# A change to a kernel

A Trainium2 kernel in raw Bass. Each change is traced through the code before it is run; then its result is given, and at the end why.

## The inputs

From the reference program:

~~~python
kernel_name = 'mk_decoder_preln_d1_seqx_r4_6592c0'
~~~

The reference program's inputs, by name, type and shape:

~~~text
x: float32 [32, 100, 256]
ctx_1024: float32 [32, 361, 256]
mask_Bx1x1xS2_if1: int32 [32, 1, 1, 361]
L0_attn_wq: float32 [1024, 256]
L0_attn_wk: float32 [1024, 256]
L0_attn_wv: float32 [1024, 256]
L0_attn_wo: float32 [256, 1024]
L0_xattn_Wq: float32 [256, 256]
L0_xattn_bq: float32 [256]
L0_xattn_Wk: float32 [256, 256]
L0_xattn_bk: float32 [256]
L0_xattn_Wv: float32 [256, 256]
L0_xattn_bv: float32 [256]
L0_xattn_Wo: float32 [256, 256]
L0_xattn_bo: float32 [256]
L0_ffn_centroids: float32 [8, 256]
L0_ffn_w1: float32 [8, 256, 1024]
L0_ffn_b1: float32 [8, 1024]
L0_ffn_w2: float32 [8, 1024, 256]
L0_ffn_b2: float32 [8, 256]
L0_ffn_gamma: float32 [8, 256]
L0_ffn_beta: float32 [8, 256]
~~~

## The kernel

This version passes the check below. Parts that the changes do not touch are left out, as marked.

~~~python
from contextlib import ExitStack
import concourse.bass as bass
from concourse import mybir
F32 = mybir.dt.float32
F32R = mybir.dt.float32r
I32 = mybir.dt.int32
U32 = mybir.dt.uint32
ALU = mybir.AluOpType
ACT = mybir.ActivationFunctionType
AX_X = mybir.AxisListType.X
B, S, D = 32, 100, 256
KD = D // 128
# ... lines 13 to 15 left out
QUAD = 4
QUADS = B // QUAD
QT_TOK = QUAD * S
GH = 4
GB = H1 // GH
# ... lines 21 to 24 left out
S2E = S2 + 1
H2, HD2 = 16, 16
KT = [121, 121, 119]
# ... lines 28 to 30 left out
E, F = 8, 1024
NF = F // 128
T = 256
TILES = (B * S + E * (T - 1)) // T
SLOTS = TILES * T
ROWW = D + 1
# ... lines 37 to 41 left out
def constants(nc, c):
    with nc.semaphore("pool_step") as pool_step, nc.Block() as block:
        @block.gpsimd
        def _(pool):
            pool.memset(c.empty[:, 0:D], 0.0).then_inc(pool_step, 1)
            pool.memset(c.empty[:, D:ROWW], NO_TOKEN).then_inc(pool_step, 1)
            pool.memset(c.ident[:], 0.0).then_inc(pool_step, 1)
            pool.memset(c.neg_ident[:], 0.0).then_inc(pool_step, 1)
            pool.memset(c.minus_half[:], -0.5).then_inc(pool_step, 1)
            pool.memset(c.ones_f[:], 1.0).then_inc(pool_step, 1)
            pool.memset(c.before[:], 1.0).then_inc(pool_step, 1)
            pool.memset(c.head_of_8[:], 1.0).then_inc(pool_step, 1)
            pool.wait_ge(pool_step, 8)
            pool.affine_select(out=c.ident[:], in_=c.ident[:], compare_op=ALU.not_equal, fill=1.0, base=0,
                               pattern=[[-1, 128]], channel_multiplier=1).then_inc(pool_step, 1)
            pool.affine_select(out=c.neg_ident[:], in_=c.neg_ident[:], compare_op=ALU.not_equal, fill=-1.0, base=0,
                               pattern=[[-1, 128]], channel_multiplier=1).then_inc(pool_step, 1)
            pool.affine_select(out=c.before[:], in_=c.before[:], compare_op=ALU.is_gt, fill=0.0, base=0,
                               pattern=[[1, S]], channel_multiplier=-1).then_inc(pool_step, 1)
            pool.affine_select(out=c.head_of_8[:], in_=c.head_of_8[:], compare_op=ALU.is_ge, fill=0.0, base=0,
                               pattern=[[-HD2, HG]], channel_multiplier=1).then_inc(pool_step, 1)
            pool.wait_ge(pool_step, 12)
            pool.affine_select(out=c.head_of_8[:], in_=c.head_of_8[:], compare_op=ALU.is_ge, fill=0.0, base=HD2 - 1,
# ... lines 65 to 72 stand in the diff
            dve.tensor_copy(c.ones_r[:], c.ones_f[:])
class Shared:
    pass
def reach(eng, semaphore, value):
    if isinstance(value, int) and value <= 0:
        return
    eng.wait_ge(semaphore, value)
def at_batch(tensor, b, cols):
    if isinstance(b, int):
        return tensor[:, b, cols]
    return tensor[:, bass.ds(b, 1), cols].rearrange("p b d -> p (b d)")
def self_attention(nc, c, x, wqkT, wvT, woT, v_dram, xs):
    with ExitStack() as ctx:
        def sb(name, shape, dt=F32):
            return ctx.enter_context(nc.sbuf_tensor(name, shape, dt))
        def psum(name, shape, dt=F32):
            return ctx.enter_context(nc.psum_tensor(name, shape, dt))
        def sem(name):
            return ctx.enter_context(nc.semaphore(name))
# ... lines 92 to 106 left out
        q_hi = sb("q_hi1", [128, 2, GH * S], F32R)
# ... lines 108 to 122 left out
        pool_passed = sem("pool_passed_a")
# ... lines 124 to 140 left out
        q_hi_ready = sem("q_hi_ready")
# ... lines 142 to 158 left out
        def pair_keys(copy, r, a):
            rows = slice(64 * a, 64 * a + 64)
            out = k_pair[rows, r % 2, 0:GH * 2 * S].rearrange("p (h g j) -> p h g j", h=GH, g=2)[:, :, a, :]
            src = k_t[rows, r // GB, GH * S * (r % GB):GH * S * (r % GB + 1)]
            return copy(out, src.rearrange("p (h j) -> p h j", h=GH))
        def bank(f):
            return ps_s[f] if f < KD else ps_t[f % 2] if f < FQ + 2 else ps_p[f % 2]
# ... lines 166 to 178 left out
        def spread(copy, f, a):
            t, dst = (f - FQ) // 2, (q_t if (f - FQ) % 2 == 0 else k_t)
            src = bank(f)[64 * a:64 * a + 64, 0:QT_TOK].rearrange("p (i s) -> p i s", s=S)
# ... lines 182 to 185 left out
        def turned_part(g, a, odd):
            src = ps_ot[64 * a:64 * a + 64, 0:4 * S].rearrange("p (g w k two) -> p g w k two", g=2, w=2, two=2)
# ... lines 188 to 193 left out
        def _(sp):
# ... lines 195 to 199 left out
            sp.dma_start(xs.rearrange("(k p) d -> p k d", p=128),
                         c.empty[:].unsqueeze(1).to_broadcast([128, SLOTS // 128, ROWW])).then_inc(c.xs_cleared, 16)
# ... lines 202 to 215 left out
        def _(act):
# ... lines 217 to 228 left out
            def leading_bits(q):
                for k in range(KD):
                    act.wait_ge(filled, q * FILLS + (k + 1))
                    act.copy(x_hi[:, k], bank(k)[:, 0:QT_TOK]).then_inc(drained_act, 1)
# ... lines 233 to 235 left out
            def round_operands(q, r):
# ... lines 237 to 239 left out
                act.copy(q_hi[:, r % 2], q_t[:, r // GB, GH * S * (r % GB):GH * S * (r % GB + 1)]
                         ).then_inc(q_hi_ready, 1)
            def quad(q, last):
# ... lines 243 to 247 left out
                for r in range(-1, ROUNDS + TAIL):
                    for f in values_in(r):
# ... lines 250 to 253 left out
                        act.copy(v_tok[0:64, i % 2, 512 * v:512 * (v + 1)], bank(f)[0:64, :]).then_inc(drained_act, 1)
# ... lines 255 to 265 left out
                    for g in in_round(r - 2)[0:1]:
# ... lines 267 to 269 left out
                        for a in range(2):
                            for odd in range(2):
                                src, hi, _ = turned_part(g, a, odd)
                                act.copy(hi, src).then_inc(ot_copied_act, 1)
# ... lines 274 to 282 left out
        def _(pool):
            pool.memset(v_ext[:, :, :, HD1:HD1 + 1], 1.0).then_inc(ones_ready, 1)
            pool.memset(k_pair[:].bitcast(F32), 0.0).then_inc(pairs_cleared, 1)
            def inverse_root(q):
                pool.wait_ge(mv_ready, q * QUAD + QUAD)
                pool.sem_inc(pool_passed, 1)
                pool.tensor_scalar(var_eps[:], mv[:, :, 1], EPS, None, ALU.add).then_inc(eps_added, 1)
# ... lines 290 to 307 left out
        def _(dve):
            def add_stats(q, i):
                dve.bn_stats(stats[:, i], at_batch(c.x, q * QUAD + i, slice(0, D))).then_inc(stats_ready, 1)
            def moments(q):
                dve.wait_ge(stats_ready, q * QUAD + QUAD)
                dve.sem_inc(dve_passed, 1)
                for i in range(QUAD):
                    dve.bn_aggr(mv[:, i], stats[:, i]).then_inc(mv_ready, 1)
            def low_bits(i):
                dve.wait_ge(w_hi_ready, i + 1)
                dve.tensor_tensor(w_lo[:, i], w_stage[:, i % 2], w_hi[:, i].bitcast(F32),
                                  ALU.subtract).then_inc(w_lo_ready, 1)
# ... lines 320 to 324 left out
            def normalize(q, i):
                dve.wait_ge(rstd_ready, q + 1)
                dve.tensor_scalar(xn[:, i], at_batch(c.x, q * QUAD + i, slice(0, D)), mv[:, i, 0:1],
                                  rstd[:, i:i + 1], ALU.subtract, ALU.mult).then_inc(xn_ready, 1)
# ... lines 329 to 335 left out
            def trailing_bits(q):
                for k in range(KD):
                    dve.wait_ge(drained_act, q * FILLS + (k + 1))
                    dve.tensor_tensor(x_lo[:, k], bank(k)[:, 0:QT_TOK], x_hi[:, k].bitcast(F32),
                                      ALU.subtract).then_inc(drained_dve, 1)
# ... lines 341 to 343 left out
            def quad(q, last):
# ... lines 345 to 356 left out
                for r in range(-1, ROUNDS + TAIL):
# ... lines 358 to 364 left out
                    for g in in_round(r - 3)[0:1]:
                        if g == 2 * GB:
                            dve.wait_ge(y_ready, q * QUAD + 2)
                        for a in range(2):
                            dve.wait_ge(ot_copied_act, q * 2 * GQ + (2 * g + 2 * a + 2))
                            for odd in range(2):
                                src, hi, lo = turned_part(g, a, odd)
                                dve.tensor_tensor(lo, src, hi.bitcast(F32), ALU.subtract).then_inc(ot_copied_dve, 1)
                    for f in values_in(r):
# ... lines 374 to 377 left out
                        dve.tensor_copy(v_tok[64:S, i % 2, 512 * v:512 * (v + 1)],
                                        bank(f)[64:S, :]).then_inc(drained_dve, 1)
                    for g in in_round(r - 2):
# ... lines 381 to 386 left out
                        dve.tensor_tensor(o_norm[:, g % 2].rearrange("p (h d) -> p h d", h=GH), o[:, :, 0:HD1],
                                          recip[:, g % 2].unsqueeze(2).to_broadcast([S, GH, HD1]),
                                          ALU.mult).then_inc(o_ready, 1)
# ... lines 390 to 394 left out
                    for g in in_round(r - 3):
                        if last_round_of_pair(r - 3):
# ... lines 397 to 399 left out
                            dve.tensor_tensor(xb, ps_y[i // 2][0:S, D * (i % 2):D * (i % 2 + 1)], xb,
                                              ALU.add).then_inc(x1_ready, 1)
# ... lines 402 to 410 left out
        def _(pe):
# ... lines 412 to 431 left out
            def quad(q, last):
# ... lines 433 to 449 left out
                for r in range(-1, ROUNDS + TAIL):
# ... lines 451 to 454 left out
                    if pair:
                        pe.wait_ge(q_hi_ready, q * ROUNDS + (r + 1))
# ... lines 457 to 520 left out
                    for g in in_round(r - 2):
                        pe.wait_ge(o_ready, q * GQ + (g + 1))
                        if g == 0:
                            reach(pe, x1_ready, q * QUAD)
# ... lines 525 to 534 left out
            quad(0, False)
            with pe.Fori(1, QUADS - 1) as q:
                quad(q, False)
# ... lines 538 to 544 stand in the diff
        def psum(name, shape, dt=F32):
            return ctx.enter_context(nc.psum_tensor(name, shape, dt))
        def sem(name):
            return ctx.enter_context(nc.semaphore(name))
# ... lines 549 to 557 left out
        bq_sb = sb("bq", [128, KD])
        bk_sb = sb("bk", [128, KD])
        bv_sb = sb("bv", [128, KD])
        bo_sb = sb("bo", [S, D])
# ... lines 562 to 564 left out
        mask_b = sb("mask_b", [B, S2E], I32)
        bias_b = sb("bias_b", [B, S2E], F32R)
        c_t = sb("c_t", [128, 2, KD, S2])
        c_hi = sb("c_hi", [128, 2, KD, S2E], F32R)
        c_lo = sb("c_lo", [128, 2, KD, S2E], F32R)
        stats = sb("stats2", [S, 6])
        mv = sb("mv2", [S, 2])
        var_eps = sb("var_eps2", [S, 1])
# ... lines 573 to 582 stand in the diff
        v_ext = sb("v_ext2", [KP, 2, 3, H2, 32])
        row_max = sb("row_max2", [S, 2, H2])
        neg_max = sb("neg_max", [HG, 2, S], F32R)
# ... lines 586 to 597 left out
        pool_passed = sem("pool_passed")
# ... lines 599 to 618 left out
        xt_filled = sem("xt_filled")
        q_filled = sem("q_filled")
        k_filled = sem("k_filled")
# ... lines 622 to 635 stand in the diff
        max_ready = sem("max2_ready")
        shifted_ready = sem("shifted2_ready")
        probs_ready = sem("probs2_ready")
# ... lines 639 to 643 left out
        ot_ready = sem("ot2_ready")
        ot_copied = sem("ot2_copied")
        y_ready = sem("y2_ready")
# ... lines 647 to 653 stand in the diff
            return b + 1 if f in (MT0, V0, V1, V2) else b + 2
        def exists(b, f):
            return not isinstance(b, int) or 0 <= fill_of(b, f) < B
        def bank(p, f):
            return ps_p[(FILLS * p + f) % 2]
        def emptied(eng, b, f):
            n = fill_of(b, f)
# ... lines 661 to 667 stand in the diff
                eng.wait_ge(mt_copied, n * 2 + (2 if f == MT1 else 1))
            else:
                eng.wait_ge(v_copied, n * 3 + {V0: 1, V1: 2, V2: 3}[f])
# ... lines 671 to 680 left out
        def more(b, ahead):
            return not isinstance(b, int) or b + ahead < B
        block = ctx.enter_context(nc.Block())
        @block.sync
        def _(sp):
            for dst, src in ((wk_st, wk), (wv_st, wv), (wq_sb, wq), (wo_sb, wo)):
                sp.dma_start(dst[:], src.rearrange("(k p) n -> p k n", p=128)).then_inc(w_loaded, 16)
            sp.dma_start(bq_sb[:], bq).then_inc(w_loaded, 16)
            sp.dma_start(bk_sb[:], bk).then_inc(w_loaded, 16)
            sp.dma_start(bv_sb[:], bv).then_inc(w_loaded, 16)
            sp.dma_start(bo_sb[:], bo.rearrange("(o n) -> o n", o=1).to_broadcast([S, D])).then_inc(w_loaded, 16)
            def context(b, p):
                reach(sp, c_lo_ready, b - 1)
                src = ctxT[row(b)].rearrange("o (k p) s -> p (o k) s", p=128) if not isinstance(b, int) else (
                    ctxT[b].rearrange("(k p) s -> p k s", p=128))
# ... lines 696 to 701 stand in the diff
            sp.dma_start(mask_b[:, 0:S2], mask).then_inc(mask_b_loaded, 16)
            sp.wait_ge(bias_ready, 1)
# ... lines 704 to 736 stand in the diff
            over_batches(sp, step)
        @block.gpsimd
        def _(pool):
            pool.memset(mask_t[:], 0).then_inc(mask_cleared, 1)
            pool.memset(mask_b[:], 1).then_inc(mask_cleared, 1)
            pool.memset(c_hi[:, :, :, S2:S2E].bitcast(F32), 0.0).then_inc(pad_ready, 1)
            pool.memset(c_lo[:, :, :, S2:S2E].bitcast(F32), 0.0).then_inc(pad_ready, 1)
            pool.wait_ge(pad_ready, 2)
            pool.memset(q2[96:98].bitcast(F32), 1.0).then_inc(pad_ready, 1)
            pool.wait_ge(pad_ready, 3)
            pool.memset(k2[96:98].bitcast(F32), 1.0).then_inc(pad_ready, 1)
# ... lines 748 to 750 left out
            pool.tensor_scalar(bias_b[:], mask_b[:], 0.0, NEG, ALU.is_equal, ALU.mult).then_inc(bias_ready, 1)
# ... lines 752 to 758 left out
            def split_context(b, p):
                pool.wait_ge(ctx_loaded[p], (b - p) * 8 + 16)
                reach(pool, v_filled, (b - 2) * 3 + 3)
                reach(pool, k_filled, (b - 2) * 2 + 2)
                pool.sem_inc(pool_passed, 1)
                pool.tensor_copy(c_hi[:, p, :, 0:S2], c_t[:, p]).then_inc(c_hi_ready, 1)
                pool.wait_ge(c_hi_ready, b + 1)
                pool.tensor_tensor(c_lo[:, p, :, 0:S2], c_t[:, p], c_hi[:, p, :, 0:S2].bitcast(F32),
                                   ALU.subtract).then_inc(c_lo_ready, 1)
            def inverse_root(b):
                pool.wait_ge(mv_ready, b + 1)
                pool.sem_inc(pool_passed, 1)
                pool.tensor_scalar(var_eps[:], mv[:, 1:2], EPS, None, ALU.add).then_inc(eps_added, 1)
                pool.wait_ge(eps_added, b + 1)
                pool.tensor_tensor(rstd[:], var_eps[:], c.minus_half[0:S, 0:1], ALU.pow).then_inc(rstd_ready, 1)
            def add_output_bias(b):
                pool.wait_ge(xn_ready, b + 1)
# ... lines 776 to 797 stand in the diff
                col = key_live[:, :, b:b + 1] if isinstance(b, int) else key_live[:, :, bass.ds(b, 1)]
                pool.tensor_copy(v_ext[:, p, :, :, HD2:HD2 + 1].rearrange("p k h o -> p k (h o)"),
# ... lines 800 to 816 stand in the diff
                    live(b + 1, 1 - p)
                    add_output_bias(b + 1)
                if more(b, 3):
# ... lines 820 to 822 left out
        def _(act):
# ... lines 824 to 826 left out
            def x_turned(b, pp):
                act.wait_ge(xt_filled, b + 1)
                reach(act, q_filled, b)
# ... lines 830 to 844 stand in the diff
                f = (V0, V1, V2)[kt]
                act.wait_ge(v_filled, b * 3 + (kt + 1))
                if kt == 0:
                    reach(act, pv_ready, (b - 2) * 4 + 4)
                n = KT[kt]
                act.copy(v_ext[0:n, pp, kt, :, 0:HD2],
                         bank(1 - pp, f)[0:n, 0:D].rearrange("p (h d) -> p h d", h=H2)).then_inc(v_copied, 1)
            def maxima(b, p, half):
                f, it = (MT0, 1 - p) if half == 0 else (MT1, p)
                act.wait_ge(mt_filled, b * 2 + (half + 1))
                reach(act, max_placed[half], b * 16)
                act.activation(neg_max[:, half], bank(it, f)[0:HG, 0:S], ACT.Copy, scale=-1.0).then_inc(mt_copied, 1)
                act.wait_ge(mt_copied, b * 2 + (half + 1))
                reach(act, shifted_ready, (b - 2) * 12 + (6 * half + 6))
                act.dma_start(q2[97:98, p, 2 * half:2 * half + 2].rearrange("p u g (a s) -> p (u g a) s", a=2).bitcast(F32),
                              neg_max[:, half].unsqueeze(1).bitcast(F32)).then_inc(max_placed[half], 16)
            def exps(b, u, kt):
                if kt == 0:
                    reach(act, pv_ready, b * 4 + (u - 1))
                i = 3 * u + kt
                act.wait_ge(shifted_ready, b * 12 + (i + 1))
                act.sem_inc(act_passed, 1)
                act.activation(probs[0:KT[kt], u % 2, kt], ps_t[i % 2][0:KT[kt], 0:4 * S], ACT.Exp,
                               scale=HD2 ** -0.5).then_inc(probs_ready, 1)
            def raw_out(b):
                act.wait_ge(pv_ready, b * 4 + 4)
                reach(act, raw_turned, b)
                act.copy(o_raw[:], ps_o[:, 0:4 * S]).then_inc(raw_copied, 1)
            def turned_out(b):
                act.wait_ge(ot_ready, b + 1)
                reach(act, y_ready, b)
                for k in range(KD):
                    ins = act.activation(o_t[:, S * k:S * (k + 1)], ps_f[:, S * k:S * (k + 1)], ACT.Identity,
                                         bias=bv_sb[:, k:k + 1])
# ... lines 879 to 891 left out
            def step(b, p):
# ... lines 893 to 920 left out
                if more(b, 1):
# ... lines 922 to 927 left out
            for half in range(2):
                act.wait_ge(max_placed[half], 16 * B)
        @block.vector
        def _(dve):
            for j, (hi, lo, st) in enumerate(((wk_hi, wk_lo, wk_st), (wv_hi, wv_lo, wv_st))):
                dve.wait_ge(w_hi_ready, j + 1)
                dve.tensor_tensor(lo[:], st[:], hi[:].bitcast(F32), ALU.subtract).then_inc(w_lo_ready, 1)
            def norm_stats(b):
                reach(dve, xn_ready, b)
                dve.bn_stats(stats[:], at_batch(c.x, b, slice(0, D))).then_inc(stats_ready, 1)
                dve.wait_ge(stats_ready, b + 1)
                dve.sem_inc(dve_passed, 1)
                dve.bn_aggr(mv[:], stats[:]).then_inc(mv_ready, 1)
            def normalize(b):
                dve.wait_ge(rstd_ready, b + 1)
                reach(dve, xt_filled, b)
                dve.tensor_scalar(xn[:], at_batch(c.x, b, slice(0, D)), mv[:, 0:1], rstd[:], ALU.subtract,
                                  ALU.mult).then_inc(xn_ready, 1)
            def keys(b, pp, g):
                dve.wait_ge(k_hi_ready, b * 2 + (g + 1))
# ... lines 948 to 953 stand in the diff
                dve.wait_ge(scores_ready, b * H2 + (h + 1))
                dve.sem_inc(dve_passed, 1)
                dve.reduce_max(row_max[:, p, h:h + 1], ps_s[h % 2][0:S, 0:S2], AX_X).then_inc(max_ready, 1)
            def maxima(b, p, first, end):
                for h in range(first, end):
                    maximum(b, p, h)
            def quotients(b):
# ... lines 961 to 964 left out
                dve.tensor_tensor(o_norm[:].rearrange("p (h d) -> p h d", h=H2), o[:, :, 0:HD2],
                                  recip[:].unsqueeze(2).to_broadcast([S, H2, HD2]), ALU.mult).then_inc(o_ready, 1)
            def residual(b):
                dve.wait_ge(y_ready, b + 1)
                dve.wait_ge(bo_added, b + 1)
                xb = at_batch(c.x, b, slice(0, D))
                dve.tensor_tensor(xb, ps_f[0:S, 0:D], xb, ALU.add).then_inc(x2_ready, 1)
            def route_stats(b):
# ... lines 973 to 975 left out
                dve.bn_stats(stats, at_batch(c.x, b, slice(0, D)))
            dve.wait_ge(w_lo_ready, 2)
            norm_stats(0)
            normalize(0)
# ... lines 980 to 988 stand in the diff
            def step(b, p):
                first = isinstance(b, int) and b == 0
                nxt = more(b, 1)
                if nxt:
                    maxima(b + 1, 1 - p, 0, 2)
                if more(b, 3):
                    norm_stats(b + 3)
                if nxt:
                    maxima(b + 1, 1 - p, 2, 4)
                if more(b, 2):
                    keys(b + 2, p, 0)
                if nxt:
                    maxima(b + 1, 1 - p, 4, 5)
# ... lines 1002 to 1008 stand in the diff
                    maxima(b + 1, 1 - p, 8, 9)
                if more(b, 3):
                    normalize(b + 3)
                if nxt:
                    maxima(b + 1, 1 - p, 9, 10)
                if not (isinstance(b, int) and b < 2):
                    route_stats(b - 2)
                if nxt:
                    maxima(b + 1, 1 - p, 10, 14)
                if not first:
                    residual(b - 1)
                if nxt:
                    maxima(b + 1, 1 - p, 14, 16)
# ... lines 1022 to 1027 left out
        def _(pe):
# ... lines 1029 to 1032 left out
            def turn_x(b, p):
                bank_free(pe, b, XT)
                pe.wait_ge(xn_ready, fill_of(b, XT) + 1)
                for k in range(KD):
                    ins = pe.transpose(bank(p, XT)[:, S * k:S * (k + 1)], xn[:, 128 * k:128 * (k + 1)],
                                       c.ident[0:S, 0:S])
                ins.then_inc(xt_filled, 1)
            def queries(b, p):
                bank_free(pe, b, Q0)
                pe.wait_ge(xt_copied, fill_of(b, Q0) + 1)
                for g in range(KD):
                    for k in range(KD):
                        ins = pe.matmul(bank(p, Q0)[:, S * g:S * (g + 1)], wq_sb[:, k, 128 * g:128 * (g + 1)],
                                        x_t[:, S * k:S * (k + 1)], start=(k == 0), stop=(k == KD - 1))
                ins.then_inc(q_filled, 1)
            def keys(b, p, g):
# ... lines 1049 to 1051 left out
                for k in range(KD):
                    cols = slice(128 * g, 128 * (g + 1))
# ... lines 1054 to 1056 left out
            def values(b, p, kt):
                f = (V0, V1, V2)[kt]
                bank_free(pe, b, f)
                rows = slice(KT0[kt], KT0[kt] + KT[kt])
# ... lines 1061 to 1064 left out
            def turn_maxima(b, p, half):
# ... lines 1066 to 1068 left out
                pe.wait_ge(max_ready, n * H2 + (HG * half + HG))
                pe.transpose(bank(p, f)[0:HG, 0:S], row_max[:, par, HG * half:HG * (half + 1)],
                             c.ident[0:S, 0:S]).then_inc(mt_filled, 1)
            def scores(b, p, h):
                if h % HG == 0:
                    pe.wait_ge(packed[p][h // HG], (b - p) * (PACKS * 8) + PACKS * 16)
# ... lines 1075 to 1078 left out
            def shifted(b, p, u, kt):
# ... lines 1080 to 1083 left out
                rows = slice(KT0[kt], KT0[kt] + n)
# ... lines 1085 to 1134 left out
            def step(b, p):
                first = isinstance(b, int) and b == 0
                nxt, next2 = more(b, 1), more(b, 2)
# ... lines 1138 to 1210 left out
    def sb(name, shape):
        return ctx.enter_context(nc.sbuf_tensor(name, shape, F32))
# ... lines 1213 to 1229 left out
def route(nc, c, centT, xs, w1, w2, gamma, beta, b1, b2, centroids):
    with ExitStack() as ctx:
        def sb(name, shape, dt=F32):
            return ctx.enter_context(nc.sbuf_tensor(name, shape, dt))
        def psum(name, shape, dt=F32):
            return ctx.enter_context(nc.psum_tensor(name, shape, dt))
        def sem(name):
            return ctx.enter_context(nc.semaphore(name))
        MAXT = (B * S + T - 1) // T
# ... lines 1239 to 1254 left out
        more = sb("more", [S, E, MAXT])
# ... lines 1256 to 1296 left out
        def _(pool):
# ... lines 1298 to 1307 left out
            for q in range(QUADS):
                cols = slice(QUAD * q, QUAD * (q + 1))
# ... lines 1310 to 1361 left out
        def _(dve):
# ... lines 1363 to 1399 left out
            src, step, k = totals, 1, 0
            while step < B:
# ... lines 1402 to 1404 left out
                src, step, k = dst, 2 * step, k + 1
# ... lines 1406 to 1427 left out
def experts(nc, c, xs, w1, w2, out):
    with ExitStack() as ctx:
        def sb(name, shape, dt=F32):
            return ctx.enter_context(nc.sbuf_tensor(name, shape, dt))
        def psum(name, shape, dt=F32):
            return ctx.enter_context(nc.psum_tensor(name, shape, dt))
        def sem(name):
            return ctx.enter_context(nc.semaphore(name))
        NH = T // 128
        HID_ACT, HID_DVE = (0, 2, 4, 6, 7), (1, 3, 5)
        rows = sb("rows", [128, 2, NH, ROWW])
# ... lines 1439 to 1459 left out
        pool_passed = sem("pool_passed4")
# ... lines 1461 to 1492 left out
        def _(sp):
            def load_rows(j, p):
                reach(sp, xf_ready, j - 1)
                reach(sp, token_ready, j - 1)
                src = xs[j * T:(j + 1) * T, :] if isinstance(j, int) else xs[bass.ds(j * T, T), :]
                sp.dma_start(rows[:, p], src.rearrange("(t r) d -> r t d", r=128)).then_inc(rows_loaded[p], 16)
# ... lines 1499 to 1508 left out
        def _(pool):
            def inverse_root(n):
                pool.wait_ge(mv_ready, n * NH + NH)
                pool.sem_inc(pool_passed, 1)
                pool.tensor_scalar(var_eps[:], mv[:, :, 1], EPS, None, ALU.add).then_inc(eps_added, 1)
                pool.wait_ge(eps_added, n + 1)
                pool.tensor_tensor(rstd[:], var_eps[:], c.minus_half[:, 0:NH], ALU.pow).then_inc(rstd_ready, 1)
            def prepare(j, p):
# ... lines 1517 to 1519 left out
                pool.tensor_tensor(xf[:, p], rows[:, p, :, 0:D], feats[:], ALU.add).then_inc(xf_ready, 1)
                inverse_root(j * 2 + 1)
            def finish(j, p):
                for t in range(NH):
                    pool.wait_ge(res_ready, NH * j + (t + 1))
                    pool.sem_inc(pool_passed, 1)
# ... lines 1526 to 1538 left out
        def _(act):
            act.wait_ge(c.tables, 16 * 5)
            def prepare(j, p):
                e = expert_of(act, c, j)
                act.wait_ge(turned, j + 1)
                act.sem_inc(act_passed, 1)
                for k in range(KD):
                    ins = act.activation(h_in[:, p, k], ps_x[:, T * k:T * (k + 1)], ACT.Identity,
                                         bias=c.bet[:, k, bass.ds(e, 1)], scale=c.gam[:, k, bass.ds(e, 1)])
# ... lines 1548 to 1551 left out
            def step(j, p, last):
                e = expert_of(act, c, j)
                for f in HID_ACT:
# ... lines 1555 to 1557 left out
                    act.sem_inc(act_passed, 1)
                    act.activation(hid[:, f], ps_h[f % 4][:, 0:T], ACT.Relu,
                                   bias=c.b1_sb[:, f, bass.ds(e, 1)]).then_inc(hid_act, 1)
# ... lines 1561 to 1564 left out
        def _(dve):
            dve.wait_ge(c.tables, 16 * 5)
            def moments(n, src):
                for t in range(NH):
                    dve.bn_stats(stats[:, t], src[:, t, 0:D]).then_inc(stats_ready, 1)
                dve.wait_ge(stats_ready, n * NH + NH)
                dve.sem_inc(dve_passed, 1)
                for t in range(NH):
                    dve.bn_aggr(mv[:, t], stats[:, t]).then_inc(mv_ready, 1)
            def normalize(n, dst, src, ready):
# ... lines 1575 to 1578 left out
                ins.then_inc(ready, 1)
# ... lines 1580 to 1583 left out
            def again(j, p):
                normalize(j * 2, feats, rows[:, p], feats_ready)
                dve.wait_ge(feats_ready, j + 1)
                dve.sem_inc(dve_passed, 1)
# ... lines 1588 to 1591 left out
            def weigh(j, p):
                e = expert_of(dve, c, j)
                reach(dve, ez_ready, j)
                dve.tensor_tensor(prod[:], feats[:], c.cen[:, bass.ds(e, 1), :].to_broadcast([128, NH, D]),
                                  ALU.mult).then_inc(prod_ready, 1)
                dve.wait_ge(prod_ready, j + 1)
                dve.tensor_reduce(z[:], prod[:], AX_X, ALU.add).then_inc(z_ready, 1)
# ... lines 1599 to 1601 left out
                dve.tensor_copy(token[:, p], rows[:, p, :, D]).then_inc(token_ready, 1)
                dve.wait_ge(ez_ready, j + 1)
                dve.tensor_scalar(ez[:], ez[:], 1.0, None, ALU.add).then_inc(alpha_step, 1)
# ... lines 1605 to 1610 left out
            def step(j, p, last):
# ... lines 1612 to 1628 left out
                for t in range(NH):
                    dve.wait_ge(y_filled, NH * j + (t + 1))
                    dve.tensor_tensor(y[:, t], ps_y[t][:, 0:D], c.b2_sb[:, bass.ds(e, 1), :].rearrange(
                        "p o d -> p (o d)"), ALU.add).then_inc(y_ready, 1)
                for t in range(NH):
                    dve.wait_ge(y_ready, NH * j + (t + 1))
                    dve.scalar_tensor_tensor(out=res[:, p, t], in0=y[:, t], scalar=alpha[:, p, t:t + 1],
                                             in1=xf[:, p, t], op0=ALU.mult, op1=ALU.add).then_inc(res_ready, 1)
            over_tiles(dve, step)
        @block.tensor
        def _(pe):
# ... lines 1640 to 1653 left out
            def step(j, p, last):
                pe.wait_ge(c.w_loaded[p], (j - p) * 16 + 32)
                pe.wait_ge(h_in_ready, j + 1)
                for f in range(NF):
                    if f >= 4:
                        copied(j, f - 4)
                    for k in range(KD):
                        ins = pe.matmul(ps_h[f % 4][:, 0:T], c.w1_sb[:, p, k, 128 * f:128 * (f + 1)], h_in[:, p, k],
                                        start=(k == 0), stop=(k == KD - 1))
                    ins.then_inc(hid_filled, 1)
                reach(pe, y_ready, NH * j)
# ... lines 1665 to 1674 left out
def build(nc, ins, out):
    c = Shared()
    with ExitStack() as ctx:
        def sb(name, shape, dt=F32):
            return ctx.enter_context(nc.sbuf_tensor(name, shape, dt))
        c.x = sb("x_all", [S, B, ROWW])
        c.ident = sb("ident", [128, 128])
        c.neg_ident = sb("neg_ident", [128, 128])
        c.ones_f = sb("ones_f", [128, 128])
        c.ones_r = sb("ones_r", [128, 128], F32R)
# ... lines 1685 to 1691 stand in the diff
        xs = nc.dram_tensor("routed_rows", (SLOTS, ROWW), F32, kind="Internal").ap()
        c.tile_expert = sb("tile_expert", [1, TILES + 1], I32)
        c.empty = sb("empty", [128, ROWW])
        c.xs_cleared = ctx.enter_context(nc.semaphore("xs_cleared"))
# ... lines 1696 to 1702 stand in the diff
            route(nc, c, ins["centT"], xs, ins["w1"], ins["w2"], ins["gamma"], ins["beta"], ins["b1"], ins["b2"],
                  ins["centroids"])
            experts(nc, c, xs, ins["w1"], ins["w2"], out.rearrange("b s d -> (b s) d"))
def kernel(**inputs):
# ... lines 1707 to 1711 left out
    lay = {
        "x": a["x"],
        "wqkT": _np.concatenate([a["L0_attn_wq"].T, a["L0_attn_wk"].T], axis=1),
        "wvT": a["L0_attn_wv"].T,
        "woT": a["L0_attn_wo"].T,
# ... lines 1717 to 1728 stand in the diff
        "centroids": a["L0_ffn_centroids"],
        "w1": a["L0_ffn_w1"],
        "w2": a["L0_ffn_w2"],
        "gamma": a["L0_ffn_gamma"].reshape(E, KD, 128).transpose(2, 1, 0),
        "beta": a["L0_ffn_beta"].reshape(E, KD, 128).transpose(2, 1, 0),
        "b1": a["L0_ffn_b1"].reshape(E, NF, 128).transpose(2, 1, 0),
# ... lines 1735 to 1737 left out
    arrays, ins = {}, {}
    for name, v in lay.items():
        v = _np.ascontiguousarray(v)
        arrays[f"in_{name}"] = v
        ins[name] = nc.dram_tensor(f"in_{name}", v.shape, _mybir.dt.from_np(v.dtype), kind="ExternalInput").ap()
    out = nc.dram_tensor("out_0", (B, S, D), F32, kind="ExternalOutput").ap()
# ... lines 1744 to 1746 left out
~~~

## The check

Each version is built for the chip and then run in the instruction-level simulator with its race detector on. The run must end, and the outputs must be finite and agree with the reference within bounds. A version can fail by a data race, a semaphore race, a deadlock, NaN or inf, wrong values, a read of memory that it has not written, or a refusal by the build. The simulator fills memory that was never written with NaN and refuses most reads of bytes that still belong to an earlier tile.

## Change 1, to the kernel above

~~~diff
--- before.py
+++ after.py
@@ -65,8 +65,6 @@
                                pattern=[[HD2, HG]], channel_multiplier=-1).then_inc(pool_step, 1)
             pool.wait_ge(pool_step, 13)
             pool.tensor_tensor(c.head_of[:], c.head_of_8[:, 0:4], c.head_of_8[:, 4:8], ALU.add).then_inc(pool_step, 1)
-            pool.wait_ge(pool_step, 14)
-            pool.tensor_tensor(c.own[:], c.head_of[:, 0:2], c.head_of[:, 2:4], ALU.add).then_inc(pool_step, 1)
         @block.vector
         def _(dve):
             dve.wait_ge(pool_step, 8)
@@ -538,7 +536,7 @@
             quad(QUADS - 1, True)
 def row(b):
     return b if isinstance(b, int) else bass.ds(b, 1)
-def cross_attention(nc, c, ctxT, mask, maskT, kb_dram, wq, wk, wv, wo, bq, bk, bv, bo):
+def cross_attention(nc, c, ctxT, mask, maskT, kb_dram, kd, qd, wq, wk, wv, wo, bq, bk, bv, bo):
     with ExitStack() as ctx:
         def sb(name, shape, dt=F32):
             return ctx.enter_context(nc.sbuf_tensor(name, shape, dt))
@@ -573,10 +571,7 @@
         rstd = sb("rstd2", [S, 1])
         xn = sb("xn2", [S, D])
         x_t = sb("x_t2", [128, KD * S])
-        q_b = sb("q_b", [128, KD, S])
-        q_hi = sb("q_hi2", [128, KD, S], F32R)
-        q_lo = sb("q_lo2", [128, KD, S])
-        q_st = sb("q_st", [128, 2, 2, KD, 2, S], F32R)
+        q_st = sb("q_st", [128, 2, 2, KD, S], F32R)
         k_st = sb("k_st", [128, 2, 2, KD, S2E], F32R)
         q2 = sb("q2", [98, 2, 4, 2, 2 * S], F32R)
         k2 = sb("k2", [98, 2, 4, 2, S2E], F32R)
@@ -622,14 +617,15 @@
         v_filled = sem("v_filled")
         mt_filled = sem("mt_filled")
         xt_copied = sem("xt_copied")
-        q_copied = sem("q_copied")
         q_hi_ready = sem("q2_hi_ready")
-        q_split = sem("q2_split")
         q_lo_ready = sem("q2_lo_ready")
         k_hi_ready = sem("k2_hi_ready")
         k_lo_ready = sem("k2_lo_ready")
         v_copied = sem("v2_copied")
         mt_copied = sem("mt_copied")
+        q_cleared = sem("q_cleared")
+        k_stored = sem("k_stored")
+        q_stored = sem("q_stored")
         packed = [[sem(f"packed{p}{half}") for half in range(2)] for p in range(2)]
         max_placed = [sem(f"max_placed{half}") for half in range(2)]
         scores_ready = sem("scores2_ready")
@@ -647,7 +643,7 @@
         x2_ready = sem("x2_ready")
         MT1, XT, K0, K1, Q0, V0, MT0, V1, V2 = range(9)
         FILLS = 9
-        PACKS = 13
+        PACKS = 5
         def fill_of(b, f):
             if f == MT1:
                 return b
@@ -661,7 +657,7 @@
             if f == XT:
                 eng.wait_ge(xt_copied, n + 1)
             elif f == Q0:
-                eng.wait_ge(q_copied, n + 1)
+                eng.wait_ge(q_lo_ready, n + 1)
             elif f in (K0, K1):
                 eng.wait_ge(k_lo_ready, n * 2 + (f - K0 + 1))
             elif f in (MT0, MT1):
@@ -696,6 +692,8 @@
                 sp.dma_start(c_t[:, p], src).then_inc(ctx_loaded[p], 16)
             context(0, 0)
             context(1, 1)
+            sp.dma_start(qd.rearrange("p t r g s -> (p t r g s)").rearrange("(r n s) -> r n s", n=16, s=S),
+                         c.empty[:, 0:S].unsqueeze(1).to_broadcast([128, 16, S])).then_inc(q_cleared, 16)
             sp.wait_ge(mask_cleared, 2)
             for kt in range(3):
                 sp.dma_start(mask_t[0:KT[kt], kt, :], maskT[KT0[kt]:KT0[kt] + KT[kt], :]).then_inc(mask_t_loaded, 16)
@@ -704,33 +702,51 @@
             sp.dma_start(kb_dram, bias_b[:].bitcast(F32)).then_inc(bias_stored, 16)
             sp.wait_ge(bias_stored, 16)
             sp.wait_ge(pad_ready, 4)
+            def store(b, p):
+                for half in range(2):
+                    reach(sp, packed[p][half], (b - p) * (PACKS * 8))
+                sp.wait_ge(k_lo_ready, b * 2 + 2)
+                sp.dma_start(kd[p].rearrange("t r n -> r t n"),
+                             k_st[:, p].rearrange("r t g n -> r t (g n)").bitcast(F32)).then_inc(k_stored, 16)
+                sp.wait_ge(q_lo_ready, b + 1)
+                for t in range(2):
+                    for a in range(2):
+                        rows = slice(64 * a, 64 * a + 64)
+                        sp.dma_start(qd[p, t, rows, :, S * a:S * (a + 1)],
+                                     q_st[rows, p, t].bitcast(F32)).then_inc(q_stored, 16)
+                sp.wait_ge(k_stored, b * 16 + 16)
+                sp.wait_ge(q_stored, b * 64 + 64)
             def pack(b, p, half):
                 ready = packed[p][half]
                 reach(sp, shifted_ready, (b - 2) * 12 + (6 * half + 6))
-                sp.wait_ge(q_lo_ready, b + 1)
-                for u in (2 * half, 2 * half + 1):
-                    rows = slice(32 * u, 32 * u + 32)
-                    for at, part in ((0, 0), (32, 0), (64, 1)):
-                        sp.dma_start(q2[at:at + 32, p, u].bitcast(F32),
-                                     q_st[rows, p, part].rearrange("p g a s -> p g (a s)").bitcast(F32)).then_inc(ready, 16)
+                us = slice(2 * half, 2 * half + 2)
+                cols = slice(2 * KD * S2E * half, 2 * KD * S2E * (half + 1))
+                keys = kd[p].rearrange("t (r u) n -> (t r) (u n)", u=4)[:, cols]
+                for at, src in ((0, keys), (64, keys[0:32])):
+                    sp.dma_start(k2[at:at + src.shape[0], p, us].rearrange("p u g n -> p (u g n)").bitcast(F32),
+                                 src).then_inc(ready, 16)
+                cols = slice(2 * KD * 2 * S * half, 2 * KD * 2 * S * (half + 1))
+                queries = qd[p].rearrange("t (r u) g s -> (t r) (u g s)", u=4)[:, cols]
+                for at, src in ((0, queries[0:32]), (32, queries)):
+                    sp.dma_start(q2[at:at + src.shape[0], p, us].rearrange("p u g s -> p (u g s)").bitcast(F32),
+                                 src).then_inc(ready, 16)
                 bias = kb_dram[row(b), :]
                 bias = bias if not isinstance(b, int) else bias.rearrange("(o n) -> o n", o=1)
-                sp.dma_start(k2[96:97, p, 2 * half:2 * half + 2].rearrange("p u g n -> p (u g) n").bitcast(F32),
+                sp.dma_start(k2[96:97, p, us].rearrange("p u g n -> p (u g) n").bitcast(F32),
                              bias.unsqueeze(1).to_broadcast([1, 4, S2E])).then_inc(ready, 16)
-                sp.wait_ge(k_lo_ready, b * 2 + 2)
-                for u in (2 * half, 2 * half + 1):
-                    rows = slice(32 * u, 32 * u + 32)
-                    for at, part in ((0, 0), (32, 1), (64, 0)):
-                        sp.dma_start(k2[at:at + 32, p, u].bitcast(F32), k_st[rows, p, part].bitcast(F32)).then_inc(ready, 16)
             def step(b, p):
                 if more(b, 4):
                     context(b + 4, p)
                 if more(b, 2):
+                    store(b + 2, p)
                     pack(b + 2, p, 0)
                     pack(b + 2, p, 1)
+            sp.wait_ge(q_cleared, 16)
+            store(0, 0)
             pack(0, 0, 0)
             pack(0, 0, 1)
             context(2, 0)
+            store(1, 1)
             pack(1, 1, 0)
             pack(1, 1, 1)
             context(3, 1)
@@ -776,22 +792,6 @@
                 pool.sem_inc(pool_passed, 1)
                 xb = at_batch(c.x, b, slice(0, D))
                 pool.tensor_tensor(xb, xb, bo_sb[:], ALU.add).then_inc(bo_added, 1)
-            def place_queries(b, p):
-                pool.wait_ge(q_copied, b + 1)
-                for half in range(2):
-                    reach(pool, packed[p][half], (b - p) * (PACKS * 8))
-                pool.sem_inc(pool_passed, 1)
-                pool.tensor_copy(q_hi[:], q_b[:]).then_inc(q_hi_ready, 1)
-                pool.wait_ge(q_hi_ready, b + 1)
-                pool.tensor_tensor(q_lo[:], q_b[:], q_hi[:].bitcast(F32), ALU.subtract).then_inc(q_split, 1)
-                pool.sem_inc(pool_passed, 1)
-                for a in range(2):
-                    pool.tensor_scalar(q_st[:, p, 0, :, a, :], q_hi[:].bitcast(F32), c.own[:, a:a + 1], None, ALU.mult)
-                pool.wait_ge(q_split, b + 1)
-                pool.sem_inc(pool_passed, 1)
-                for a in range(2):
-                    ins = pool.tensor_scalar(q_st[:, p, 1, :, a, :], q_lo[:], c.own[:, a:a + 1], None, ALU.mult)
-                ins.then_inc(q_lo_ready, 1)
             def live(b, p):
                 reach(pool, pv_ready, (b - 2) * 4 + 4)
                 pool.sem_inc(pool_passed, 1)
@@ -800,17 +800,13 @@
                                  col.to_broadcast([KP, 3, H2])).then_inc(live_ready, 1)
             inverse_root(0)
             split_context(0, 0)
-            place_queries(0, 0)
             inverse_root(1)
             split_context(1, 1)
-            place_queries(1, 1)
             live(0, 0)
             add_output_bias(0)
             inverse_root(2)
             split_context(2, 0)
             def step(b, p):
-                if more(b, 2):
-                    place_queries(b + 2, p)
                 if more(b, 3):
                     inverse_root(b + 3)
                 if more(b, 1):
@@ -830,15 +826,14 @@
                 act.copy(x_t[:], bank(pp, XT)[:, 0:KD * S]).then_inc(xt_copied, 1)
             def queries(b, pp):
                 act.wait_ge(q_filled, b + 1)
-                reach(act, q_lo_ready, b)
+                reach(act, q_stored, (b - 1) * 64)
                 for g in range(KD):
-                    ins = act.activation(q_b[:, g], bank(pp, Q0)[:, S * g:S * (g + 1)], ACT.Identity,
+                    ins = act.activation(q_st[:, pp, 0, g], bank(pp, Q0)[:, S * g:S * (g + 1)], ACT.Identity,
                                          bias=bq_sb[:, g:g + 1])
-                ins.then_inc(q_copied, 1)
+                ins.then_inc(q_hi_ready, 1)
             def keys(b, pp, g):
                 act.wait_ge(k_filled, b * 2 + (g + 1))
-                for half in range(2):
-                    reach(act, packed[pp][half], (b - pp) * (PACKS * 8))
+                reach(act, k_stored, (b - 1) * 16)
                 act.activation(k_st[:, pp, 0, g], bank(pp, K0 + g)[:, 0:S2E], ACT.Identity,
                                bias=bk_sb[:, g:g + 1]).then_inc(k_hi_ready, 1)
             def values(b, pp, kt):
@@ -948,6 +943,13 @@
                 dve.scalar_tensor_tensor(out=k_st[:, pp, 1, g], in0=bank(pp, K0 + g)[:, 0:S2E],
                                          scalar=bk_sb[:, g:g + 1], in1=k_st[:, pp, 0, g].bitcast(F32),
                                          op0=ALU.add, op1=ALU.subtract).then_inc(k_lo_ready, 1)
+            def queries(b, pp):
+                dve.wait_ge(q_hi_ready, b + 1)
+                for g in range(KD):
+                    ins = dve.scalar_tensor_tensor(out=q_st[:, pp, 1, g], in0=bank(pp, Q0)[:, S * g:S * (g + 1)],
+                                                   scalar=bq_sb[:, g:g + 1], in1=q_st[:, pp, 0, g].bitcast(F32),
+                                                   op0=ALU.add, op1=ALU.subtract)
+                ins.then_inc(q_lo_ready, 1)
             def maximum(b, p, h):
                 if h % HG == 0:
                     reach(dve, mt_filled, (b - 2) * 2 + (h // HG + 1))
@@ -980,9 +982,11 @@
             norm_stats(1)
             keys(0, 0, 0)
             keys(0, 0, 1)
+            queries(0, 0)
             normalize(1)
             keys(1, 1, 0)
             keys(1, 1, 1)
+            queries(1, 1)
             norm_stats(2)
             normalize(2)
             maxima(0, 0, 0, 16)
@@ -1002,7 +1006,11 @@
                 if more(b, 2):
                     keys(b + 2, p, 1)
                 if nxt:
-                    maxima(b + 1, 1 - p, 5, 8)
+                    maxima(b + 1, 1 - p, 5, 6)
+                if more(b, 2):
+                    queries(b + 2, p)
+                if nxt:
+                    maxima(b + 1, 1 - p, 6, 8)
                 if not first:
                     quotients(b - 1)
                 if nxt:
@@ -1685,7 +1693,6 @@
         c.before = sb("before", [S, S])
         c.head_of_8 = sb("head_of_8", [128, HG])
         c.head_of = sb("head_of", [128, 4])
-        c.own = sb("own", [128, 2])
         c.route_stats = sb("route_stats", [S, B, 6])
         c.minus_half = sb("minus_half", [128, B])
         v_dram = nc.dram_tensor("v_rows", (B, S, O1), F32, kind="Internal").ap()
@@ -1696,7 +1703,9 @@
         constants(nc, c)
         self_attention(nc, c, ins["x"], ins["wqkT"], ins["wvT"], ins["woT"], v_dram, xs)
         kb_dram = nc.dram_tensor("key_bias_rows", (B, S2E), F32, kind="Internal").ap()
-        cross_attention(nc, c, ins["contextT"], ins["mask"], ins["maskT"], kb_dram, ins["wq2T"], ins["wk2T"], ins["wv2T"],
+        kd = nc.dram_tensor("packed_keys", (2, 2, 128, KD * S2E), F32, kind="Internal").ap()
+        qd = nc.dram_tensor("packed_queries", (2, 2, 128, KD, 2 * S), F32, kind="Internal").ap()
+        cross_attention(nc, c, ins["contextT"], ins["mask"], ins["maskT"], kb_dram, kd, qd, ins["wq2T"], ins["wk2T"], ins["wv2T"],
                         ins["wo2T"], ins["bq"], ins["bk"], ins["bv"], ins["bo"])
         with ExitStack() as late:
             expert_buffers(nc, c, late)
@@ -1717,12 +1726,12 @@
         "contextT": a["ctx_1024"].transpose(0, 2, 1),
         "mask": a["mask_Bx1x1xS2_if1"].reshape(B, S2),
         "maskT": a["mask_Bx1x1xS2_if1"].reshape(B, S2).T,
-        "wq2T": a["L0_xattn_Wq"].T,
-        "wk2T": a["L0_xattn_Wk"].T,
+        "wq2T": a["L0_xattn_Wq"].T.reshape(D, 2, 4, 2, 16).transpose(0, 1, 3, 4, 2).reshape(D, D),
+        "wk2T": a["L0_xattn_Wk"].T.reshape(D, 2, 4, 2, 16).transpose(0, 1, 3, 4, 2).reshape(D, D),
         "wv2T": a["L0_xattn_Wv"].T.reshape(D, 2, 4, 32).transpose(0, 2, 1, 3).reshape(D, D),
         "wo2T": a["L0_xattn_Wo"].T.reshape(2, 4, 32, D).transpose(1, 0, 2, 3).reshape(D, D),
-        "bq": a["L0_xattn_bq"].reshape(KD, 128).T,
-        "bk": a["L0_xattn_bk"].reshape(KD, 128).T,
+        "bq": a["L0_xattn_bq"].reshape(2, 4, 2, 16).transpose(0, 2, 3, 1).reshape(KD, 128).T,
+        "bk": a["L0_xattn_bk"].reshape(2, 4, 2, 16).transpose(0, 2, 3, 1).reshape(KD, 128).T,
         "bv": a["L0_xattn_bv"].reshape(2, 4, 32).transpose(1, 0, 2).reshape(KD, 128).T,
         "bo": a["L0_xattn_bo"],
         "centT": a["L0_ffn_centroids"].T,
~~~

### Trace

1. Hunks in order.
- `constants`: drops the `c.own` add and its `pool_step` 14 wait.
- `cross_attention` signature: gains `kd`, `qd`.
- Buffers: `q_b`, `q_hi`, `q_lo` go; `q_st` becomes [128,2,2,KD,S].
- Semaphores: `q_copied`, `q_split` go; `q_cleared`, `k_stored`, `q_stored` come.
- `PACKS` 13 to 5; Q0 counts as emptied on `q_lo_ready`.
- SP: a clear of `qd`; new `store`; `pack` reads DRAM.
- Pool: `place_queries` removed.
- ACT: `queries` writes `q_st` hi; `keys` waits on `k_stored`.
- DVE: new `queries`, called in prologue and step.
- `build`: `own` removed, two Internal DRAM tensors added.
- `kernel`: columns of wq, wk and entries of bq, bk permuted.

2. Column permutation. `.reshape(D, 2, 4, 2, 16).transpose(0, 1, 3, 4, 2)` turns (g,u,a,d) into (g,a,d,u), so partition 64a+4d+u of group g holds head (u,g,a), element d. The biases use `transpose(0, 2, 3, 1)`, the same order. Old `pack` took `rows = slice(32 * u, 32 * u + 32)`, row 16a+d. In the new read `"t (r u) n -> (t r) (u n)"` with u=4, r = 16a+d. The row within a 32-block is the same as before.

3. Are the split parts in the right blocks? Old q2: rows 0 hi, 32 hi, 64 lo; old k2: hi, lo, hi. New: `((0, keys), (64, keys[0:32]))` gives k2 0..31 hi, 32..63 lo, 64..95 hi. `((0, queries[0:32]), (32, queries))` gives q2 hi, hi, lo. They agree.

4. Shapes. KT sums to 361, and S2E is S2+1; `k_st[:, p]` is [128,2,2,S2E], stored as [128,2,2·S2E] into `kd[p]` seen as r t n. With S2E=361, `cols` is 1444·half and the destination is 2·2·361=1444 wide. For q: 2·2·2·100=800, destination u g s = 2·2·200=800. Merging (t r) needs t stride = 32 × r stride: 128·KD·S2E = 32·(4·KD·S2E), true; the same holds for `qd`. Later SBUF dimensions step inside a partition, as the Trainium skill demands of DMA operands.

5. Is the zero block for the other head present, now that `own` masking is gone? Store writes `qd[p, t, rows, :, S * a:S * (a + 1)]` from rows 64a..64a+63. Other cells come from the clear: 2·2·128·2·200 = 204800 elements = 128·16·100, all of `qd`, both parities. The source is `c.empty[:, 0:S]`, zeroed over 0:D in `constants`; S=100 stays left of the NO_TOKEN column. SP does `sp.wait_ge(q_cleared, 16)` before `store(0, 0)`. Later stores write only the same diagonal cells, so zeros persist. No cell of either tensor is read unwritten: `kd` is written whole by each store.

6. DRAM ordering. The skill says DMAs on one queue are not ordered, so each edge needs a full-count wait. Write to read: store posts one k DMA (16) and four q DMAs (64), then waits `b * 16 + 16` and `b * 64 + 64`: b=0: 16, 64; b=1: 32, 128; b=31: 512, 2048. Read to next write: `reach(sp, packed[p][half], (b - p) * (PACKS * 8))`. A pack posts 2+2+1 = 5 DMAs, 80. b=2, p=0: 80; b=3, p=1: 80; b=31, p=1: 1200 = 15·80. PE waits `(b - p) * (PACKS * 8) + PACKS * 16`: 80 at b=0, matching. Both halves are awaited. Since store waits out its own DMAs before the next store, no partial count can borrow a later increment.

7. Reuse of `q_st` and `k_st`. ACT: `reach(act, q_stored, (b - 1) * 64)`; b=0,1 skip; b=2 needs 64, which is store(0), the last reader of parity 0; b=31 needs 1920, store(29). `k_stored`, (b-1)·16, likewise. DVE writes the lo halves behind `q_hi_ready`/`k_hi_ready`, hence behind those ACT waits. SP reads after `q_lo_ready` b+1 and `k_lo_ready` 2b+2, each implying hi.

8. PSUM bank of Q0. ACT reads it, then increments `q_hi_ready` on its last instruction; the skill gives ScalarE a strict FIFO. DVE starts after `dve.wait_ge(q_hi_ready, b + 1)`, so two readers do not collide. PE refills after `q_lo_ready`, now incremented by the last DVE read. The count stays one per batch with one incrementer. The DVE operand form (in0 PSUM, scalar and in1 SBUF) has one PSUM tensor and both SBUF operands start at partition 0.

9. Does DVE `queries` read the right value? in0+bq−hi gives the remainder left after rounding to F32R; hi is PSUM+bq rounded on write by ACT. Equivalent to the former q_b split.

10. q2/k2 overwrite: pack still waits `shifted_ready` (b-2)·12+6 or 12, the last readers. Row 97 of q2 is written by ACT's own DMA and lies outside 0..95; row 96 of k2 is written only by the bias DMA. Disjoint.

11. Removed Pool waits. Does another Pool operation lean on `place_queries`? `inverse_root(1)` overwrites `var_eps`; its wait `mv_ready` 2 follows `xn_ready` 1, hence `rstd_ready` 1, hence the earlier pow. `split_context` carries its own c_hi_ready, v_filled, k_filled waits. `add_output_bias` waits on xn_ready. `live` uses `key_live`, whose writes and waits are in omitted lines; not decided here.

12. Deadlock. DVE now stops on q_hi_ready(b+2) between maxima 5 and 6 of b+1. Fill order K0, K1, Q0, V0, MT0: Q0's bank was K0's, drained by DVE keys(b+2,0), already past. MT0 needs maxima 0..7 and comes after Q0. A cycle would come, for one, if PE placed scores(b+1,8), which needs a bank freed by maximum 6, before Q0, or if ACT placed its queries behind such work. PE's and ACT's step orders are left out. DVE's own slots put K1 just before maximum 5, and Q0 is the next fill, so the printed order leaves no cycle.

13. Prologue: DVE queries(0,0) precedes normalize(1). PE queries(0) needs only xt_copied 1, from normalize(0); ACT's x_turned(1) does `reach(act, q_filled, b)`, so Q0(0) is meant before x_t of batch 1. SP: store(0) needs k_lo 2, q_lo 1; context(2,0) needs c_lo_ready 1; store(1,1) needs k_lo 4, q_lo 2, all of which DVE reaches before maxima(0). No cycle.

14. Weighing: `c.own` has no printed user left, SBUF shrinks, semaphores rise by one. The riskiest new access is pack's DRAM read of `qd`, closed by `sp.wait_ge(q_stored, b * 64 + 64)` and by `q_cleared`. The residual risk is the unseen PE/ACT order against the new DVE wait. The forecast is a pass.

Verdict before the run: it passes the check (chance of passing: 84 in 100).

### Result

The version passed the check. It also gave the right result on a Trainium2 chip.

## Why change 1 passed

A near version failed with a data race:

~~~text
PsumBankConflict: PSUM bank conflict (core 0): DVE READ(psb_p0) and the earlier Activation READ(psb_p0) both use PSUM bank 0, partitions 0-31, and nothing orders them: the earlier instruction is Activation instruction #863 and engine DVE is only synchronized with Activation instructions through #862.
Prior Instruction I-4170 : ACT Activation out=[dt.float32r@q_st_set+100:[[800, 128], [1, 100]]] in=[dt.float32@psb_p0_set+100:[[512, 128], [1, 100]], dt.float32@bq_set+1:[[2, 128], [1, 1]], 1, 0] func=ActivationFunctionType.Identity  update:S[q2_hi_ready]++1
[cut]
~~~

From that version to this one:

~~~diff
--- before.py
+++ after.py
@@ -829,6 +829,7 @@
                 reach(act, q_stored, (b - 1) * 64)
                 for g in range(KD):
-                    act.activation(q_st[:, pp, 0, g], bank(pp, Q0)[:, S * g:S * (g + 1)], ACT.Identity,
-                                   bias=bq_sb[:, g:g + 1]).then_inc(q_hi_ready, 1)
+                    ins = act.activation(q_st[:, pp, 0, g], bank(pp, Q0)[:, S * g:S * (g + 1)], ACT.Identity,
+                                         bias=bq_sb[:, g:g + 1])
+                ins.then_inc(q_hi_ready, 1)
             def keys(b, pp, g):
                 act.wait_ge(k_filled, b * 2 + (g + 1))
@@ -944,6 +945,6 @@
                                          op0=ALU.add, op1=ALU.subtract).then_inc(k_lo_ready, 1)
             def queries(b, pp):
+                dve.wait_ge(q_hi_ready, b + 1)
                 for g in range(KD):
-                    dve.wait_ge(q_hi_ready, b * 2 + (g + 1))
                     ins = dve.scalar_tensor_tensor(out=q_st[:, pp, 1, g], in0=bank(pp, Q0)[:, S * g:S * (g + 1)],
                                                    scalar=bq_sb[:, g:g + 1], in1=q_st[:, pp, 0, g].bitcast(F32),
~~~

The easiest place to break is the Q0 bank. Both 100-column halves of the query fill lie in one PSUM bank, and two engines now read it: ScalarE for the high part, VectorE for the low part. The PSUM page says that two engines on one bank and quadrant collide even when both only read, at any columns.

In the near version ACT incremented `q_hi_ready` after each half, and VectorE waited `b * 2 + (g + 1)`. VectorE could therefore read its first half while ACT still read its second. The message names that state: ACT's read I-4170 of `psb_p0` at +100 with bias `bq` +1, the `g` = 1 half, was not ordered with a VectorE read synchronized only through Activation instruction #862, one short of #863.

This version puts `ins.then_inc(q_hi_ready, 1)` after the loop and `dve.wait_ge(q_hi_ready, b + 1)` before VectorE's loop. ScalarE is strict FIFO, so the last activation's increment means that both reads are over. The refill waits for `q_lo_ready`, set by VectorE's last read.

The DRAM path holds through `sp.wait_ge(k_stored, b * 16 + 16)`, `sp.wait_ge(q_stored, b * 64 + 64)`, `sp.wait_ge(q_cleared, 16)` and store's `packed` waits.

The trace in hindsight. Step 8 decided it, closing the ACT and VectorE reads of Q0's bank.

Step 4 is false in "With S2E=361" and "1444·half". `mask_t` takes the `KT` rows of `maskT`, which has S2 rows. 121+121+119 = 361 is S2, so S2E = 362 and the slice is 1448·half. Both sides scale alike, so the conclusion stands.

Step 5 is false in "`kd` is written whole by each store": a store writes only `kd[p]`, one parity. The pack after it reads that same `kd[p]`, so no unwritten cell is read.

Step 10 is false in "row 96 of k2 is written only by the bias DMA": `pool.memset(k2[96:98].bitcast(F32), 1.0)` writes it too. SP passes `sp.wait_ge(pad_ready, 4)` before its first pack, so the conclusion stands.

Step 13 is false in "needs only xt_copied 1, from normalize(0)". `queries` also calls `bank_free(pe, b, Q0)`, and ACT's copy increments `xt_copied`; `normalize` increments `xn_ready`. It is also false in "all of which DVE reaches": `c_lo_ready` is incremented by Pool's `split_context`, not by VectorE.

Steps 11 to 13 rested on left-out lines: `live`'s source and the PE and ACT orders. The pass settles those doubts for the simulator; the separate chip run gave the right result.

To carry over. When a change makes a second engine read a PSUM bank in pieces, check that its first read waits for the other engine's last read of that bank in the same quadrants, not just of the matching piece.
